# Shared expert in the mixture-of-experts phase: gate and up rows packed into one product, with half-partition handling on ScalarE, TensorE and VectorE, and the matching weight layout

A Trainium2 kernel in raw Bass, reviewed for correctness before it was run.

## The reference

~~~python
import numpy as np
import jax
import jax.numpy as jnp
def _softmax(x, axis=-1):
    return jax.nn.softmax(x, axis=axis)
def _gelu(x):
    return jax.nn.gelu(x, approximate=True)
def _silu(x):
    return jax.nn.silu(x)
def _sigmoid(x):
    return jax.nn.sigmoid(x)
def _layernorm(x, axis=-1, eps=1e-05):
    m = jnp.mean(x, axis=axis, keepdims=True)
    v = jnp.var(x, axis=axis, keepdims=True)
    return (x - m) / jnp.sqrt(v + eps)
def _scatter_add(tgt, idx, src, axis=0):
    return tgt.at[idx].add(src)
def _segment_sum(src, seg, n):
    return jax.ops.segment_sum(src, seg, n)
kernel_name = 'mk_hybrid_d1_jaxref_r8_85aea2'
def setup_inputs(seed: int=0):
    np.random.seed(seed)
    _w = jnp.asarray
    def _L0_attn_a_setup():
        import jax, jax.numpy as jnp
        import numpy as np
        B, S, E, H = (2, 256, 256, 16)
        D = E // H
        NEG = -1e+30
        def alibi_slopes(n_heads):
            return jnp.asarray(2.0 ** (-8.0 * np.arange(1, n_heads + 1) / n_heads), dtype=jnp.float32)
        key = jax.random.key(seed)
        ks = jax.random.split(key, 5)
        sc = 0.02
        return {'x': jax.random.normal(ks[0], (B, S, E), dtype=jnp.float32), 'Wq': jax.random.normal(ks[1], (E, E), dtype=jnp.float32) * sc, 'Wk': jax.random.normal(ks[2], (E, E), dtype=jnp.float32) * sc, 'Wv': jax.random.normal(ks[3], (E, E), dtype=jnp.float32) * sc, 'Wo': jax.random.normal(ks[4], (E, E), dtype=jnp.float32) * sc, 'bo': jnp.zeros((E,), dtype=jnp.float32)}
    _L0_attn_a_in = _L0_attn_a_setup()
    def _L0_attn_b_setup():
        import jax, jax.numpy as jnp
        import numpy as np
        B, S, D_IN = (2, 256, 256)
        D_OUT, DL, H = (256, 64, 16)
        DH = D_OUT // H
        key = jax.random.key(seed)
        ks = jax.random.split(key, 20)
        g = lambda k, shp: jax.random.normal(k, shp, dtype=jnp.float32) * 0.02
        return {'x': jax.random.normal(ks[0], (B, S, D_IN), dtype=jnp.float32), 'wq_w': g(ks[1], (D_IN, D_OUT)), 'wq_b': g(ks[2], (D_OUT,)), 'wk_w': g(ks[3], (D_IN, D_OUT)), 'wk_b': g(ks[4], (D_OUT,)), 'wkl_w': g(ks[5], (D_OUT, DL)), 'wkl_b': g(ks[6], (DL,)), 'wv_w': g(ks[7], (D_IN, D_OUT)), 'wv_b': g(ks[8], (D_OUT,)), 'wvl_w': g(ks[9], (D_OUT, DL)), 'wvl_b': g(ks[10], (DL,)), 'upk_w': g(ks[11], (H, DL, DH)), 'upk_b': g(ks[12], (H, DH)), 'upv_w': g(ks[13], (H, DL, DH)), 'upv_b': g(ks[14], (H, DH)), 'wo_w': g(ks[15], (D_OUT, D_OUT)), 'wo_b': g(ks[16], (D_OUT,))}
    _L0_attn_b_in = _L0_attn_b_setup()
    def _L0_ffn_setup():
        import jax, jax.numpy as jnp
        import numpy as np
        H = 256
        E = 64
        I = 64
        SI = 64
        TOP_K = 8
        B, T = (2, 64)
        key = jax.random.key(seed)
        ks = jax.random.split(key, 8)
        s = 0.02
        return {'h': jax.random.normal(ks[0], (B, T, H), jnp.float32), 'gate_w': jax.random.normal(ks[1], (E, H), jnp.float32) * s, 'gu_w': jax.random.normal(ks[2], (E, 2 * I, H), jnp.float32) * s, 'dp_w': jax.random.normal(ks[3], (E, H, I), jnp.float32) * s, 'sh_gate_w': jax.random.normal(ks[4], (SI, H), jnp.float32) * s, 'sh_up_w': jax.random.normal(ks[5], (SI, H), jnp.float32) * s, 'sh_down_w': jax.random.normal(ks[6], (H, SI), jnp.float32) * s, 'sh_gate1_w': jax.random.normal(ks[7], (1, H), jnp.float32) * s}
    _L0_ffn_in = _L0_ffn_setup()
    _d = {'L0_attn_a_x': _L0_attn_a_in['x'], 'L0_attn_a_Wq': _L0_attn_a_in['Wq'], 'L0_attn_a_Wk': _L0_attn_a_in['Wk'], 'L0_attn_a_Wv': _L0_attn_a_in['Wv'], 'L0_attn_a_Wo': _L0_attn_a_in['Wo'], 'L0_attn_a_bo': _L0_attn_a_in['bo'], 'L0_attn_b_wq_w': _L0_attn_b_in['wq_w'], 'L0_attn_b_wq_b': _L0_attn_b_in['wq_b'], 'L0_attn_b_wk_w': _L0_attn_b_in['wk_w'], 'L0_attn_b_wk_b': _L0_attn_b_in['wk_b'], 'L0_attn_b_wkl_w': _L0_attn_b_in['wkl_w'], 'L0_attn_b_wkl_b': _L0_attn_b_in['wkl_b'], 'L0_attn_b_wv_w': _L0_attn_b_in['wv_w'], 'L0_attn_b_wv_b': _L0_attn_b_in['wv_b'], 'L0_attn_b_wvl_w': _L0_attn_b_in['wvl_w'], 'L0_attn_b_wvl_b': _L0_attn_b_in['wvl_b'], 'L0_attn_b_upk_w': _L0_attn_b_in['upk_w'], 'L0_attn_b_upk_b': _L0_attn_b_in['upk_b'], 'L0_attn_b_upv_w': _L0_attn_b_in['upv_w'], 'L0_attn_b_upv_b': _L0_attn_b_in['upv_b'], 'L0_attn_b_wo_w': _L0_attn_b_in['wo_w'], 'L0_attn_b_wo_b': _L0_attn_b_in['wo_b'], 'L0_ffn_gate_w': _L0_ffn_in['gate_w'], 'L0_ffn_gu_w': _L0_ffn_in['gu_w'], 'L0_ffn_dp_w': _L0_ffn_in['dp_w'], 'L0_ffn_sh_gate_w': _L0_ffn_in['sh_gate_w'], 'L0_ffn_sh_up_w': _L0_ffn_in['sh_up_w'], 'L0_ffn_sh_down_w': _L0_ffn_in['sh_down_w'], 'L0_ffn_sh_gate1_w': _L0_ffn_in['sh_gate1_w']}
    _x0 = _d['L0_attn_a_x']
    _d['L0_attn_a_x'] = jax.random.normal(jax.random.fold_in(jax.random.key(seed), 1), (1, 2048, 256), dtype=_x0.dtype)
    del _x0
    return _d
def reference(L0_attn_a_x, L0_attn_a_Wq, L0_attn_a_Wk, L0_attn_a_Wv, L0_attn_a_Wo, L0_attn_a_bo, L0_attn_b_wq_w, L0_attn_b_wq_b, L0_attn_b_wk_w, L0_attn_b_wk_b, L0_attn_b_wkl_w, L0_attn_b_wkl_b, L0_attn_b_wv_w, L0_attn_b_wv_b, L0_attn_b_wvl_w, L0_attn_b_wvl_b, L0_attn_b_upk_w, L0_attn_b_upk_b, L0_attn_b_upv_w, L0_attn_b_upv_b, L0_attn_b_wo_w, L0_attn_b_wo_b, L0_ffn_gate_w, L0_ffn_gu_w, L0_ffn_dp_w, L0_ffn_sh_gate_w, L0_ffn_sh_up_w, L0_ffn_sh_down_w, L0_ffn_sh_gate1_w):
    def _L0_attn_a_ref(x, Wq, Wk, Wv, Wo, bo):
        import jax, jax.numpy as jnp
        import numpy as np
        B, S, E, H = (2, 256, 256, 16)
        D = E // H
        NEG = -1e+30
        def alibi_slopes(n_heads):
            return jnp.asarray(2.0 ** (-8.0 * np.arange(1, n_heads + 1) / n_heads), dtype=jnp.float32)
        b, s, e = x.shape
        q = (x @ Wq).reshape(b, s, H, D).transpose(0, 2, 1, 3)
        k = (x @ Wk).reshape(b, s, H, D).transpose(0, 2, 1, 3)
        v = (x @ Wv).reshape(b, s, H, D).transpose(0, 2, 1, 3)
        scores = jnp.einsum('bhqd,bhkd->bhqk', q, k)
        i = jnp.arange(s)[:, None]
        j = jnp.arange(s)[None, :]
        causal = j <= i
        scores = jnp.where(causal[None, None], scores, NEG)
        bias = alibi_slopes(H)[:, None, None] * (j - i).astype(jnp.float32)
        scores = scores + bias[None]
        scores = scores / jnp.sqrt(jnp.float32(D))
        w = jax.nn.softmax(scores, axis=-1)
        ctx = jnp.einsum('bhqk,bhkd->bqhd', w, v).reshape(b, s, e)
        return ctx @ Wo + bo
    def _L0_attn_b_ref(x, wq_w, wq_b, wk_w, wk_b, wkl_w, wkl_b, wv_w, wv_b, wvl_w, wvl_b, upk_w, upk_b, upv_w, upv_b, wo_w, wo_b):
        import jax, jax.numpy as jnp
        import numpy as np
        B, S, D_IN = (2, 256, 256)
        D_OUT, DL, H = (256, 64, 16)
        DH = D_OUT // H
        b, s, _ = x.shape
        k_lat = (x @ wk_w + wk_b) @ wkl_w + wkl_b
        v_lat = (x @ wv_w + wv_b) @ wvl_w + wvl_b
        q = (x @ wq_w + wq_b).reshape(b, s, H, DH).transpose(0, 2, 1, 3)
        k = jnp.einsum('bsl,hld->bhsd', k_lat, upk_w) + upk_b[None, :, None, :]
        v = jnp.einsum('bsl,hld->bhsd', v_lat, upv_w) + upv_b[None, :, None, :]
        scores = jnp.einsum('bhqd,bhkd->bhqk', q, k) / jnp.sqrt(jnp.float32(DH))
        causal = jnp.tril(jnp.ones((s, s), dtype=bool))
        scores = jnp.where(causal[None, None], scores, -jnp.inf)
        attn = jax.nn.softmax(scores, axis=-1)
        out = jnp.einsum('bhqk,bhkd->bhqd', attn, v)
        out = out.transpose(0, 2, 1, 3).reshape(b, s, D_OUT)
        return out @ wo_w + wo_b
    def _L0_ffn_ref(h, gate_w, gu_w, dp_w, sh_gate_w, sh_up_w, sh_down_w, sh_gate1_w):
        import jax, jax.numpy as jnp
        import numpy as np
        H = 256
        E = 64
        I = 64
        SI = 64
        TOP_K = 8
        B, T = (2, 64)
        Bb, Tt, Hh = h.shape
        x = h.reshape(Bb * Tt, Hh)
        N = x.shape[0]
        logits = x @ gate_w.T
        topv, topi = jax.lax.top_k(logits, TOP_K)
        rw = jax.nn.softmax(topv.astype(jnp.float32), axis=-1).astype(x.dtype)
        W = jnp.zeros((N, E), x.dtype).at[jnp.arange(N)[:, None], topi].set(rw)
        gu = jnp.einsum('nh,eih->nei', x, gu_w)
        gate, up = (gu[..., :I], gu[..., I:])
        inter = jax.nn.silu(gate) * up
        inter_w = inter * W[:, :, None]
        out = jnp.einsum('nei,ehi->nh', inter_w, dp_w)
        sh_inter = jax.nn.silu(x @ sh_gate_w.T) * (x @ sh_up_w.T)
        sh_out = sh_inter @ sh_down_w.T
        sh_g = jax.nn.sigmoid(x @ sh_gate1_w.T)
        out = out + sh_g * sh_out
        return out.reshape(Bb, Tt, Hh)
    x = L0_attn_a_x
    x = x + _L0_attn_a_ref(_layernorm(x, axis=-1), L0_attn_a_Wq, L0_attn_a_Wk, L0_attn_a_Wv, L0_attn_a_Wo, L0_attn_a_bo)
    x = x + _L0_ffn_ref(_layernorm(x, axis=-1), L0_ffn_gate_w, L0_ffn_gu_w, L0_ffn_dp_w, L0_ffn_sh_gate_w, L0_ffn_sh_up_w, L0_ffn_sh_down_w, L0_ffn_sh_gate1_w)
    x = x + _L0_attn_b_ref(_layernorm(x, axis=-1), L0_attn_b_wq_w, L0_attn_b_wq_b, L0_attn_b_wk_w, L0_attn_b_wk_b, L0_attn_b_wkl_w, L0_attn_b_wkl_b, L0_attn_b_wv_w, L0_attn_b_wv_b, L0_attn_b_wvl_w, L0_attn_b_wvl_b, L0_attn_b_upk_w, L0_attn_b_upk_b, L0_attn_b_upv_w, L0_attn_b_upv_b, L0_attn_b_wo_w, L0_attn_b_wo_b)
    x = x + _L0_ffn_ref(_layernorm(x, axis=-1), L0_ffn_gate_w, L0_ffn_gu_w, L0_ffn_dp_w, L0_ffn_sh_gate_w, L0_ffn_sh_up_w, L0_ffn_sh_down_w, L0_ffn_sh_gate1_w)
    return x
_drawn_inputs = setup_inputs
def setup_inputs(seed=0):
    import zlib
    import numpy as np
    out = dict(_drawn_inputs(seed))
    spreads = {'L0_attn_a_bo': (0.0, 0.1)}
    factors = {'L0_attn_a_Wq': 8.0,
     'L0_attn_a_Wk': 8.0,
     'L0_attn_a_Wv': 3.762,
     'L0_attn_a_Wo': 3.757,
     'L0_attn_b_wq_w': 8.0,
     'L0_attn_b_wq_b': 8.0,
     'L0_attn_b_wk_w': 8.0,
     'L0_attn_b_wk_b': 64.0,
     'L0_attn_b_wkl_w': 8.0,
     'L0_attn_b_wkl_b': 64.0,
     'L0_attn_b_wv_w': 8.0,
     'L0_attn_b_wv_b': 8.0,
     'L0_attn_b_wvl_w': 8.0,
     'L0_attn_b_wvl_b': 8.0,
     'L0_attn_b_upk_w': 8.0,
     'L0_attn_b_upk_b': 64.0,
     'L0_attn_b_upv_w': 8.0,
     'L0_attn_b_upv_b': 22.576,
     'L0_attn_b_wo_w': 8.0,
     'L0_attn_b_wo_b': 22.024,
     'L0_ffn_gate_w': 8.0,
     'L0_ffn_gu_w': 8.0,
     'L0_ffn_dp_w': 8.0,
     'L0_ffn_sh_gate_w': 6.824,
     'L0_ffn_sh_up_w': 6.871,
     'L0_ffn_sh_down_w': 6.846,
     'L0_ffn_sh_gate1_w': 8.0}
    for name, (base, spread) in spreads.items():
        noise = np.random.default_rng([zlib.crc32(name.encode()), seed]).standard_normal(out[name].shape)
        drawn = base * np.exp(spread * noise) if base else spread * noise
        out[name] = jnp.asarray(drawn.astype(out[name].dtype))
    for name, factor in factors.items():
        out[name] = (out[name] * factor).astype(out[name].dtype)
    return out
~~~

## The kernel before

This version passed the check below.

Parts that the change does not touch are left out, as marked.

~~~python
from contextlib import ExitStack
import numpy as np
import concourse.bass as bass
from concourse import mybir
F32 = mybir.dt.float32
F32R = mybir.dt.float32r
BF16 = mybir.dt.bfloat16
ALU = mybir.AluOpType
ACT = mybir.ActivationFunctionType
AX = mybir.AxisListType
P = 128
S = 2048
E = 256
T = S // P
KC = E // P
QB = 512
NB = S // QB
TPB = QB // P
H = 16
D = E // H
DL = 64
EPS = 1e-5
NEG = -1e30
VLOW = -3e38
Q_PARTS, K_PARTS = (0, 0, 1), (0, 1, 0)
PAIR = 2 * D
ROW_BIAS = len(Q_PARTS) * PAIR
ROW_MAX = ROW_BIAS + 2
ROWS = ROW_MAX + 4
GH = 4
G = H // GH
UP, DOWN = list(range(NB)), list(range(NB))[::-1]
BLOCKS = [(g, b) for g in range(G) for b in (UP if g < G - 1 else DOWN)]
NP = 3
FILL = 256
NSTAGE = 3
NMAX, NPV = 3, 1
NEXP = 64
EI = 64
TOPK = 8
GC = NEXP + 2
PAIRS = NEXP // 2
RT = T // 2
ROUTE_STEPS = RT + 10
EW = KC * 2 * P + E
FB = 1024
NFB = S // FB
W_COLS = {"q": E, "k": E, "v": E, "kl": 2 * DL, "vl": DL, "upk": E, "upv": E}
W_CHUNKS = {"q": KC, "k": KC, "v": KC, "kl": KC, "vl": KC, "upk": 1, "upv": 1}
W_OFF, NWB = {}, 0
# ... lines 51 to 53 left out
NWA = W_OFF["kl"]
W_ORDER = [["q", "k", "v"], ["k", "q", "kl", "upk", "v", "vl", "upv"]]
STAGED = ["Q0", "K0", "Q1", "K1"]
LOADS_AFTER = {"K0": "fresh", "Q1": 0, "K1": 1}
def core_plan():
    SIGNAL, ROWS_BACK, LOAD = 250, 7000, 12000
# ... lines 60 to 177 left out
def build(nc, A, parts="afbf"):
    plan = core_plan()
    ctx = ExitStack()
    with ctx:
        def sem(name):
            return ctx.enter_context(nc.semaphore(name))
        def tile(name, shape, dt=F32, stack=ctx):
            return stack.enter_context(nc.sbuf_tensor(f"{name}_t", shape, dt))
        exp_banks = [ctx.enter_context(nc.psum_tensor(f"exp_banks{i}", [P, 2, QB], F32)) for i in range(2)]
        max_banks = [ctx.enter_context(nc.psum_tensor(f"max_bank{i}", [P, QB], F32)) for i in range(NMAX)]
        pv_banks = [ctx.enter_context(nc.psum_tensor(f"pv_bank{i}", [P, QB], F32)) for i in range(NPV)]
        BANK = [exp_banks[0][:, 0, :], exp_banks[0][:, 1, :], exp_banks[1][:, 0, :], exp_banks[1][:, 1, :],
                *(bank[:, :] for bank in max_banks + pv_banks)]
        NBANK = len(BANK)
# ... lines 192 to 262 left out
        q_parts = nc.dram_tensor("q_parts", [2, E, S], F32).ap()
        k_parts = nc.dram_tensor("k_parts", [2, E, S], F32).ap()
        slope_parts = nc.dram_tensor("slope_parts", [2, H, S], F32).ap()
        zero_rows = nc.dram_tensor("zero_rows", [D, 2 * S], F32).ap()
        one_rows = nc.dram_tensor("one_rows", [2, S], F32).ap()
        max_rows = nc.dram_tensor("max_rows", [4, 2, S], F32).ap()
        route_rows = [nc.dram_tensor(f"route_rows{f}", [GC, S], F32).ap() for f in range(2)]
# ... lines 270 to 317 left out
        gu_product = sem("gu_product")
        silu_done = sem("silu_done")
        gated = sem("gated")
        weighted = sem("weighted")
        i_high = sem("i_high")
        i_split = sem("i_split")
        down_done = sem("down_done")
        moe_sums = sem("moe_sums")
        x_out = sem("x_out")
        STAGES = {("a", 0): [("T", 8), ("Q0", 4), ("K0", 4), ("V0", 4), ("Q1", 4), ("V1", 4), ("K1", 4),
# ... lines 328 to 331 left out
        WITH_HI = {"T", "Q0", "Q1", "K0", "K1", "VM", "VL", "KM", "KL"}
# ... lines 333 to 350 left out
        e_of = {}
        n = 0
        for layer in range(2):
            for g, b in BLOCKS:
                for j in range(TPB * (b + 1)):
                    e_of[layer, g, b, j] = n
                    n += 1
        mu_of = {}
        for item in plan:
            if item[0] in ("max", "turn", "ctx", "turn_ctx", "project"):
                mu_of[item] = len(mu_of)
        MU = len(mu_of)
        def block_no(layer, g, b):
            return layer * G * NB + BLOCKS.index((g, b))
        FRESH_LOADS, LOADS = 9, 10
        HU = 2 * (PAIRS + 1)
        def split_base(f, fb):
            return f * (1 + NFB * PAIRS) + 1 + fb * PAIRS
        W_BANK, F_BANK = (NBANK - 2, 2), 4
        def split_no(f, fb, pair):
            return split_base(f, fb) + pair + (fb > 0)
        def unit_base(f, fb):
            return (f * NFB + fb) * HU
        def turned(t, part, order=UP):
            return lambda i: t[:, part, i % KC, order[i // KC] * QB:(order[i // KC] + 1) * QB]
        def in_block(t, part):
            return lambda i: t[:, part, i // NB, (i % NB) * QB:(i % NB + 1) * QB]
        PROJECTIONS = [[name for name, _ in STAGES[phase] if name not in ("T", "core")]
                       for phase in (("a", 0), ("b", 1))]
        LAT_OF = {"VL": slice(0, DL), "KL": slice(DL, 2 * DL)}
        def in_lat(name, part):
# ... lines 382 to 384 left out
        def staged(layer, name, tiles):
            return lambda i: tiles[staged_no(layer, name, i) % NSTAGE][:, :]
        def bias_col(name, half=0, rows=slice(0, P)):
            return lambda i: bias_cols[rows, bias_of_col[name] + half + i // NB:bias_of_col[name] + half + i // NB + 1]
        block = ctx.enter_context(nc.Block())
        def experts_dma(sp, f, last, store):
            sp.wait_ge(max_free, (f + 1) * MU)
            def load_raw(fb, q, k, first=False):
                if not first:
                    sp.wait_ge(dn_split, split_base(f, fb) + q - 1)
                sp.dma_start(e_raw[k][:, :], A["experts"][q]).then_inc(raw_in[k], 16)
            def load_wide(fb, q, k, value):
                if value is not None:
                    sp.wait_ge(weighted, value)
                rows = route_rows[f][bass.ds(2 * q, 2), fb * FB:(fb + 1) * FB]
                sp.dma_start(wide[k][:, :],
                             rows.rearrange("e (o c) -> e o c", o=1).broadcast_to([2, EI, FB])).then_inc(wide_in[k], 16)
            for fb in range(NFB):
                at = unit_base(f, fb)
                for k in range(2):
                    load_raw(fb, k, k, first=(f == 0 and fb == 0))
                if fb == 0:
                    sp.dma_start(e_raw[2][:, :], A["experts"][PAIRS]).then_inc(raw_in[2], 16)
                sp.wait_ge(bank_free, first_unit["f", f, f"W{fb}"] + 2)
                tokens = slice(fb * FB, (fb + 1) * FB)
                sp.dma_start(route_rows[f][:, tokens], route_rows_sb[:, tokens]).then_inc(rows_out, 16)
                sp.wait_ge(rows_out, 16 * (2 * f + fb + 1))
                for k in range(2):
                    load_wide(fb, k, k, at - 2 * k if at else None)
                if fb and last:
                    for i in range(FB // QB):
                        sp.wait_ge(bank_free, first_unit["f", f, "F0"] + 2 * (i + 1))
                        store(i)
                with sp.Fori(1, PAIRS // 2) as i:
                    for k in range(2):
                        load_raw(fb, 2 * i + k, k)
# ... lines 421 to 423 left out
        def _(sp):
# ... lines 425 to 453 left out
            def attention(kind, layer):
# ... lines 455 to 510 left out
                for g, b in BLOCKS:
# ... lines 512 to 514 left out
                    for p in range(2):
                        for r, rows in ((ROW_MAX, neg_hi), (ROW_MAX + 2, neg_lo)):
                            sp.dma_start(Qp[s][r:r + 2, p, b * QB:(b + 1) * QB].bitcast(F32),
                                         rows[8 * p:8 * p + 8, n % 2, :].bitcast(F32)).then_inc(neg_in, 16)
                    sp.wait_ge(neg_in, 64 * (n + 1))
                    if (g, b) == (0, 1):
# ... lines 521 to 545 left out
        def experts_pool(pool, f):
            def split(k, cols, high, low, value):
                pool.tensor_tensor(e_hi[k][:, cols], e_raw[k][:, cols], ones[:, :].broadcast_to([P, cols.stop - cols.start]),
                                   ALU.mult).then_inc(high, 1)
                pool.wait_ge(high, value)
                pool.tensor_tensor(e_lo[k][:, cols], e_raw[k][:, cols], e_hi[k][:, cols].bitcast(F32), ALU.subtract)\
                    .then_inc(low, 1)
            GU, DN = slice(0, EW - E), slice(EW - E, EW)
            for fb in range(NFB):
                at, sb = unit_base(f, fb), split_base(f, fb)
                loads = (f * NFB + fb) * PAIRS // 2
                def pair(i, k, used, sb=sb):
                    pool.wait_ge(raw_in[k], 16 * (loads + 1 + i))
                    if used is not None:
                        pool.wait_ge(gu_product, used)
# ... lines 561 to 579 left out
        def _(pool):
# ... lines 581 to 596 left out
            def attention(kind, layer):
# ... lines 598 to 601 left out
                for name in W_ORDER[layer]:
                    cols = slice(W_OFF[name], W_OFF[name] + W_CHUNKS[name] * W_COLS[name])
                    pool.tensor_tensor(w_hi[:, cols], w_raw[:, cols], ones[:, :].broadcast_to([P, cols.stop - cols.start]),
                                       ALU.mult).then_inc(w_high, 1)
                    pool.wait_ge(w_high, w_ready(layer, name))
                    pool.tensor_tensor(w_lo[:, cols], w_raw[:, cols], w_hi[:, cols].bitcast(F32), ALU.subtract)\
                        .then_inc(w_split, 1)
                    if name == "kl":
# ... lines 610 to 617 left out
                if layer == 0:
                    pool.wait_ge(g_in, 16)
                    pool.tensor_copy(g_hi[:, :], g_raw[:, :]).then_inc(g_split, 1)
                    pool.wait_ge(g_split, 1)
                    pool.tensor_tensor(g_lo[:, :], g_raw[:, :], g_hi[:, :].bitcast(F32), ALU.subtract).then_inc(g_split, 1)
                pool.wait_ge(wpost_in, 16 * (layer + 1))
                wp = w_post_raw[:, :].rearrange("p (k e) -> p k e", k=KC)
                pool.tensor_copy(w_post[:, 0, :, :], wp).then_inc(wpost_split, 1)
                pool.wait_ge(wpost_split, 2 * layer + 1)
                pool.tensor_tensor(w_post[:, 1, :, :], wp, w_post[:, 0, :, :].bitcast(F32), ALU.subtract)\
                    .then_inc(wpost_split, 1)
                pool.wait_ge(consts_in, 48)
# ... lines 630 to 634 left out
            for kind, n in phases:
                if kind != "f":
                    attention(kind, n)
                else:
                    experts_pool(pool, n)
        def experts_act(act, f, high_parts):
            phase = ("f", f)
            high_parts(phase, "T", KC * NB, turned(xT, 0, order_of[phase]))
            def route_exps(half):
                tiles = slice(half * RT, (half + 1) * RT)
                act.wait_ge(route_step, ROUTE_STEPS * (2 * f + half) + 2)
                act.activation(route[:, tiles, :], route[:, tiles, :], ACT.Exp).then_inc(route_exp, 1)
            route_exps(0)
            for fb in range(NFB):
                at = unit_base(f, fb)
                def unit(v, s, first=False):
                    act.wait_ge(gu_product, at + v + 1)
                    if not first:
                        act.wait_ge(gated, at + v - 1)
                    act.activation(silu[s][:, :], BANK[2 * s], ACT.Silu).then_inc(silu_done, 1)
                    act.wait_ge(weighted, at + v + 1)
                    if not first:
                        act.wait_ge(down_done, at + v - 1)
                    act.activation(i_hi[s][:, :], inter[s][:, :], ACT.Copy).then_inc(i_high, 1)
                for v in range(4):
                    unit(v, v % 2, first=(at == 0 and v < 2))
                    if fb == 0 and v == 1:
                        route_exps(1)
                with act.Fori(1, PAIRS // 2) as i:
                    for r in range(4):
                        unit(4 * i + r, r % 2)
                for v in range(2 * PAIRS, HU):
                    unit(v, v % 2)
                act.wait_ge(down_done, at + HU)
                if fb:
                    act.wait_ge(product, first_unit["f", f, "F0"] + 4)
                for n in range(2 * KC):
                    act.activation(moe_out[:, n // 2, (n % 2) * QB:(n % 2 + 1) * QB], BANK[4 + n], ACT.Copy)\
                        .then_inc(moe_sums, 1)
        @block.scalar
        def _(act):
            def high_parts(phase, name, count, dst, bias=None, rows=slice(0, P)):
                for i in range(count):
                    u = first_unit[(*phase, name)] + i
                    act.wait_ge(product, u + 1)
                    if phase[0] != "f" and name in STAGED:
                        n = staged_no(phase[1], name, i)
                        if n >= NSTAGE:
                            act.wait_ge(part_out[n % NSTAGE], 32 * (n // NSTAGE))
                    bank = BANK[u % NBANK][rows, :]
                    if bias is None:
                        act.activation(dst(i), bank, ACT.Copy).then_inc(hi_done, 1)
                    else:
                        act.activation(dst(i), bank, ACT.Identity, bias=bias(i)).then_inc(hi_done, 1)
            def attention(kind, layer):
                phase = (kind, layer)
                high_parts(phase, "T", KC * NB, turned(xT, 0, order_of[phase]))
                if layer == 0:
                    act.wait_ge(consts_in, 48)
                    act.activation(slope_hi[:, :], slope_raw[:, :], ACT.Copy).then_inc(slopes_ready, 1)
                for name in PROJECTIONS[layer]:
                    if name in STAGED:
# ... lines 697 to 702 left out
                    else:
                        rows = LAT_OF[name]
                        high_parts(phase, name, NB, in_lat(name, 0), bias_col(name[0].lower() + "l", 0, rows), rows)
                act.wait_ge(product, first_unit[kind, layer, "core"])
                act.wait_ge(bank_free, first_unit[kind, layer, "core"])
                for item in plan:
# ... lines 709 to 717 left out
                    elif item[0] == "out":
# ... lines 719 to 721 left out
                        if n % (G * NB) >= 2:
                            before = BLOCKS[BLOCKS.index((g, b)) - 2]
                            act.wait_ge(max_product, layer * MU + mu_of["ctx", before[0], before[1]] + 1)
                        act.activation(sums[:, n % 2, :], pv_banks[n % NPV][:, :], ACT.Copy).then_inc(sums_out, 1)
                    elif item[0] == "turn_ctx":
                        mu = layer * MU + mu_of[item]
                        act.wait_ge(max_product, mu + 1)
                        act.activation(turned(contextT, 0)(item[1] * KC + item[2]), max_banks[mu % NMAX][:, :], ACT.Copy)\
                            .then_inc(ctx_high, 1)
            for kind, n in phases:
# ... lines 732 to 735 left out
        def experts_pe(pe, f, turn, bank_of, three_passes):
# ... lines 737 to 751 left out
            def turn_routes(half):
                if half == 0:
                    pe.wait_ge(bank_free, first_unit["f", f, "W0"])
                pe.wait_ge(route_step, ROUTE_STEPS * (2 * f + half + 1))
                for i in range(NB // 2):
                    bank = BANK[W_BANK[half] + i]
                    for t in range(TPB):
                        last = pe.transpose(bank[0:GC, t * P:(t + 1) * P], route[:, half * RT + i * TPB + t, :], ident[:, :])
                    last.then_inc(product, 1)
            def gate_up(fb, v, k, s, new_pair, split_value, first=False):
                if new_pair:
                    pe.wait_ge(gu_split, split_value)
                if not first:
                    pe.wait_ge(gated, unit_base(f, fb) + v - 1)
                tokens = slice(fb * FB + s * QB, fb * FB + (s + 1) * QB)
                for n in range(2):
                    last = three_passes(BANK[2 * s + n],
                                        lambda a, c: (e_hi, e_lo)[a][k][:, (2 * c + n) * P:(2 * c + n + 1) * P],
                                        lambda a, c: xT[:, a, c, tokens], KC)
                last.then_inc(gu_product, 1)
            pe.wait_ge(bank_free, first_unit["f", f, "W0"])
            for v in range(2):
                gate_up(0, v, 0, v, v == 0, split_no(f, 0, 0), first=True)
            turn_routes(0)
            for fb in range(NFB):
                at, sb = unit_base(f, fb), split_base(f, fb)
                def down(v, k, s, new_pair, split_value, start=False, stop=False):
                    if new_pair:
                        pe.wait_ge(dn_split, split_value)
                    pe.wait_ge(i_split, at + v + 1)
                    for m in range(KC):
                        cols = slice(EW - E + m * P, EW - E + (m + 1) * P)
                        last = three_passes(BANK[4 + 2 * m + s], lambda a, c: (e_hi, e_lo)[a][k][:, cols],
                                            lambda a, c: (i_hi, i_lo)[a][s][:, :], 1, start, stop)
                    last.then_inc(down_done, 1)
                def four(i, first=False, last=False):
                    for r in range(4):
                        k, pair = (1, 2 * i + 1) if r < 2 else (0, 2 * i + 2)
                        if last and r >= 2:
                            gate_up(fb, 4 * i + r + 2, 2, r % 2, False, None)
                        else:
                            gate_up(fb, 4 * i + r + 2, k, r % 2, r % 2 == 0,
                                    split_no(f, fb, 1) if first and r < 2 else sb + pair + 1)
                        down(4 * i + r, r // 2, r % 2, r % 2 == 0,
                             split_no(f, fb, r // 2) if first else sb + 2 * i + r // 2 + 1, start=first and r < 2)
                four(0, first=True)
                with pe.Fori(1, PAIRS // 2 - 1) as i:
                    four(i)
                four(PAIRS // 2 - 1, last=True)
                for v in range(2 * PAIRS, HU):
                    down(v, 2, v % 2, False, None, stop=True)
                if fb == 0:
                    turn_routes(1)
                    for v in range(2):
                        if v == 1:
                            pe.wait_ge(bank_free, first_unit["f", f, "W1"] + 2)
                        gate_up(1, v, 0, v, v == 0, split_no(f, 1, 0))
                pe.wait_ge(moe_sums, 4 * (f * NFB + fb + 1))
                for i in range(FB // P // 2):
                    bank = BANK[F_BANK + i]
                    for n in range(2 * KC):
                        t, m = 2 * i + n // 2, n % 2
                        last = pe.transpose(bank[:, n * P:(n + 1) * P], moe_out[:, m, t * P:(t + 1) * P], ident[:, :])
                    last.then_inc(product, 1)
            pe.wait_ge(bank_free, first_unit["f", f, "F1"] + 4)
        @block.tensor
        def _(pe):
            def bank_of(u):
                if u >= NBANK:
                    pe.wait_ge(bank_free, u - NBANK + 1)
                return BANK[u % NBANK]
            def three_passes(out, stationary, moving, chunks, start=True, stop=True):
                order = [(k, a, c) for k in range(chunks) for a, c in ((0, 0), (0, 1), (1, 0))]
                for n, (k, a, c) in enumerate(order):
# ... lines 826 to 828 left out
            def turn(phase):
                for i in range(KC * NB):
# ... lines 831 to 835 left out
                    last.then_inc(product, 1)
            def features(phase, name, w, src, halves, chunks=KC, first=False):
                pe.wait_ge(w_split, w_ready(phase[1], w))
                for i in range(len(halves) * NB):
                    m, b = halves[i // NB], i % NB
                    bank = bank_of(first_unit[(*phase, name)] + i)
                    if first and i < NB:
                        pe.wait_ge(bank_free, first_unit[(*phase, "T")] + KC * (order_of[phase].index(b) + 1))
                    three_passes(bank, lambda a, k: weight((w_hi, w_lo)[a], w, k, slice(m * P, (m + 1) * P)),
                                 lambda c, k: src(c, k, slice(b * QB, (b + 1) * QB)), chunks).then_inc(product, 1)
            def latent(phase, name, w, since):
                pe.wait_ge(w_split, w_ready(phase[1], w))
                pe.wait_ge(bank_free, first_unit[(*phase, since)] + 2 * NB)
                for b in range(NB):
                    bank = bank_of(first_unit[(*phase, name)] + b)
                    three_passes(bank[0:W_COLS[w], :], lambda a, k: weight((w_hi, w_lo)[a], w, k, slice(0, W_COLS[w])),
                                 lambda c, k: mid[:, c, k, b * QB:(b + 1) * QB], KC).then_inc(product, 1)
            def token_pair(bank, pair, stationary, moving, chunks):
# ... lines 854 to 980 left out
        def experts_dve(dve, f, statistics, normalise, low_parts):
            phase = ("f", f)
            low_parts(phase, "T", KC * NB, turned(xT, 0, order_of[phase]), turned(xT, 1, order_of[phase]))
            for i in range(NB):
                u = first_unit["f", f, "R"] + i
                dve.wait_ge(product, u + 1)
                dve.tensor_copy(route_rows_sb[:, i * QB:(i + 1) * QB], BANK[u % NBANK][0:GC, :]).then_inc(bank_free, 1)
            for i in range(NB):
                u = first_unit["f", f, "RT"] + i
                dve.wait_ge(product, u + 1)
                dve.tensor_copy(logits[:, i * TPB:(i + 1) * TPB, :],
                                BANK[u % NBANK].rearrange("p (t c) -> p t c", t=TPB)[:, :, 0:GC]).then_inc(bank_free, 1)
            dve.wait_ge(bank_free, first_unit["f", f, "RT"] + NB)
            def routing_parts(half):
                tiles = slice(half * RT, (half + 1) * RT)
                return (tiles, ROUTE_STEPS * (2 * f + half), logits[:, tiles, 0:NEXP], route[:, tiles, 0:NEXP],
                        chosen[:, tiles, :])
            def top_experts(half):
# ... lines 999 to 1001 left out
                dve.wait_ge(top_done, RT * (2 * f + half + 1))
                dve.tensor_tensor(weight, logit, top[:, tiles, 0:1].broadcast_to([P, RT, NEXP]), ALU.subtract)\
                    .then_inc(route_step, 1)
                dve.tensor_scalar(route[:, tiles, NEXP:GC], logits[:, tiles, NEXP:GC], -1.0, None, ALU.mult)\
                    .then_inc(route_step, 1)
                for t in range(tiles.start, tiles.stop):
                    dve.match_replace(out=chosen[:, t, :], in_to_replace=top[:, t, :], in_values=logits[:, t, 0:NEXP],
                                      imm_value=VLOW).then_inc(route_step, 1)
            def routing(half):
# ... lines 1011 to 1014 left out
                dve.wait_ge(route_step, step + 3 + RT)
                dve.tensor_tensor(weight, weight, picked, ALU.mult).then_inc(route_step, 1)
                dve.wait_ge(route_step, step + 4 + RT)
                dve.tensor_reduce(route_sum[:, tiles], weight, AX.X, ALU.add).then_inc(route_step, 1)
                dve.wait_ge(route_step, step + 5 + RT)
                dve.reciprocal(route_inv[:, tiles], route_sum[:, tiles]).then_inc(route_step, 1)
                gate = route[:, tiles, NEXP:NEXP + 1]
                dve.tensor_scalar(gate, gate, 1.0, None, ALU.add).then_inc(route_step, 1)
                dve.wait_ge(route_step, step + 7 + RT)
                inv = route_inv[:, tiles].rearrange("p (t o) -> p t o", o=1).broadcast_to([P, RT, NEXP])
                dve.tensor_tensor(weight, weight, inv, ALU.mult).then_inc(route_step, 1)
                dve.reciprocal(gate, gate).then_inc(route_step, 1)
                dve.memset(route[:, tiles, NEXP + 1:GC], 0.0).then_inc(route_step, 1)
            def rows_out_of_psum(half):
                for i in range(NB // 2):
                    u = first_unit["f", f, f"W{half}"] + i
                    dve.wait_ge(product, u + 1)
                    cols = slice(half * FB + i * QB, half * FB + (i + 1) * QB)
                    dve.tensor_copy(route_rows_sb[:, cols], BANK[W_BANK[half] + i][0:GC, :]).then_inc(bank_free, 1)
            top_experts(0)
            routing(0)
            rows_out_of_psum(0)
            for fb in range(NFB):
                at = unit_base(f, fb)
                loads = [(f * NFB + fb) * (PAIRS // 2 + 1), (f * NFB + fb) * PAIRS // 2]
                def unit(v, s, k, load, first=False):
                    dve.wait_ge(silu_done, at + v + 1)
                    if not first:
                        dve.wait_ge(i_split, at + v - 1)
                    dve.tensor_tensor(inter[s][:, :], BANK[2 * s + 1], silu[s][:, :], ALU.mult).then_inc(gated, 1)
                    if s == 0:
                        dve.wait_ge(wide_in[k], 16 * load)
                    dve.wait_ge(gated, at + v + 1)
                    dve.tensor_tensor(inter[s][:, :], inter[s][:, :], wide[k][:, s * QB:(s + 1) * QB], ALU.mult)\
                        .then_inc(weighted, 1)
                    dve.wait_ge(i_high, at + v + 1)
                    if not first:
                        dve.wait_ge(down_done, at + v - 1)
                    dve.tensor_tensor(i_lo[s][:, :], inter[s][:, :], i_hi[s][:, :].bitcast(F32), ALU.subtract)\
                        .then_inc(i_split, 1)
                for v in range(4):
                    unit(v, v % 2, v // 2, loads[v // 2] + 1, first=(at == 0 and v < 2))
                    if fb == 0 and v == 1:
                        top_experts(1)
                    elif fb == 0 and v == 3:
                        routing(1)
                    elif fb == 1 and v % 2:
                        normalise(phase, v // 2)
                with dve.Fori(1, PAIRS // 2) as i:
                    for r in range(4):
                        unit(4 * i + r, r % 2, r // 2, loads[r // 2] + 1 + i)
                for v in range(2 * PAIRS, HU):
                    unit(v, v % 2, 0, loads[0] + PAIRS // 2 + 1)
                if fb == 0:
                    rows_out_of_psum(1)
                for i in range(FB // P // 2):
                    u = first_unit["f", f, f"F{fb}"] + i
                    dve.wait_ge(product, u + 1)
                    t = fb * FB // P + 2 * i
                    dve.tensor_tensor(x[:, t:t + 2, :], BANK[F_BANK + i].rearrange("p (t e) -> p t e", t=2),
                                      x[:, t:t + 2, :], ALU.add).then_inc(bank_free, 1)
                for b in range(fb * FB // QB, (fb + 1) * FB // QB):
                    dve.wait_ge(bank_free, first_unit["f", f, f"F{fb}"] + 2 * (b - fb * FB // QB) + 2)
                    statistics(phase, b)
                    if fb == 1:
                        normalise(phase, b)
        @block.vector
        def _(dve):
# ... lines 1083 to 1091 left out
            def normalise(phase, b):
                n = norm_of.get(phase, -1) + 1
                if n < len(phases):
                    dve.wait_ge(rstd_done, n * NB + order_of[phases[n]].index(b) + 1)
                    for t in range(b * TPB, (b + 1) * TPB):
                        dve.tensor_scalar(xn[:, t, :], x[:, t, :], mean_var[:, t, 0:1], rstd[:, t:t + 1],
                                          ALU.subtract, ALU.mult).then_inc(xn_done, 1)
            def low_parts(phase, name, count, hi, lo, bias=None, rows=slice(0, P)):
                for i in range(count):
                    u = first_unit[(*phase, name)] + i
                    dve.wait_ge(hi_done, first_hi[(*phase, name)] + i + 1)
                    bank = BANK[u % NBANK][rows, :]
                    if bias is None:
                        dve.tensor_tensor(lo(i), bank, hi(i).bitcast(F32), ALU.subtract).then_inc(bank_free, 1)
                    else:
                        dve.scalar_tensor_tensor(out=lo(i), in0=bank, scalar=bias(i), in1=hi(i).bitcast(F32),
                                                 op0=ALU.add, op1=ALU.subtract).then_inc(bank_free, 1)
            def attention(kind, layer):
                phase = (kind, layer)
                def values_out(first, at):
                    for i in range(NB):
                        dve.wait_ge(product, first + i + 1)
                        for t in range(2):
                            bank = BANK[(first + i) % NBANK][:, t * E:(t + 1) * E].rearrange("p (h d) -> p h d", h=H)
                            dst = values[:, 2 * (at + i) + t, :, 0:D]
                            if layer == 0:
# ... lines 1118 to 1145 left out
                for item in plan:
                    if item[0] == "max":
# ... lines 1148 to 1168 left out
                        if t % TPB == TPB - 1 and h == GH - 1 and c == b:
# ... lines 1170 to 1174 left out
                            dve.tensor_reduce(neg_max[:, slot, :, :], chunk_max[:, slot, :, :, 0:b + 1], AX.X, ALU.max,
                                              negate=True).then_inc(neg_done, 1)
                    elif item[0] == "turn":
                        _, g, b = item
# ... lines 1179 to 1188 left out
                    elif item[0] == "ctx":
# ... lines 1190 to 1200 left out
                        dve.tensor_tensor(out.rearrange("p t (h d) -> p t h d", h=GH),
                                          bank[:, :, 0:D].rearrange("p (t h) d -> p t h d", h=GH),
                                          inv.broadcast_to([P, TPB, GH, D]), ALU.mult).then_inc(max_free, 1)
                    elif item[0] == "turn_ctx":
                        _, b, k = item
# ... lines 1206 to 1208 left out
                        dve.tensor_tensor(turned(contextT, 1)(i), max_banks[mu % NMAX][:, :],
                                          turned(contextT, 0)(i).bitcast(F32), ALU.subtract).then_inc(max_free, 1)
                    elif item[0] == "project":
                        i = item[1]
# ... lines 1213 to 1231 left out
_INPUTS = ("x", "w_a", "w_a_post", "w_b", "w_b_post", "bias_cols", "bias_rows", "slopes", "router", "experts")
def lay_out(L):
    def chunks(w):
        return w.reshape(KC, P, -1).transpose(1, 0, 2).reshape(P, -1)
    def top(w):
        return np.concatenate([w, np.zeros_like(w)], 0)
    def bottom(w):
        return np.concatenate([np.zeros_like(w), w], 0)
    a = {k[len("L0_attn_a_"):]: np.asarray(v) for k, v in L.items() if k.startswith("L0_attn_a_")}
    b = {k[len("L0_attn_b_"):]: np.asarray(v) for k, v in L.items() if k.startswith("L0_attn_b_")}
    f = {k[len("L0_ffn_"):]: np.asarray(v) for k, v in L.items() if k.startswith("L0_ffn_")}
    up = {n: b[f"up{n}_w"].transpose(1, 0, 2).reshape(DL, E) for n in "kv"}
    w_a = np.concatenate([chunks(a["Wq"]), chunks(a["Wk"]), chunks(a["Wv"])], 1)
    w_b = np.concatenate([chunks(b["wq_w"]), chunks(b["wk_w"]), chunks(b["wv_w"]), chunks(bottom(b["wkl_w"].T).T),
                          chunks(b["wvl_w"]), bottom(up["k"]), top(up["v"])], 1)
    bias_cols = np.stack([b["wq_b"][0:P], b["wq_b"][P:E], b["wk_b"][0:P], b["wk_b"][P:E], b["wv_b"][0:P], b["wv_b"][P:E],
                          b["upk_b"].reshape(E)[0:P], b["upk_b"].reshape(E)[P:E], bottom(b["wkl_b"]), top(b["wvl_b"])], 1)
    bias_rows = np.stack([a["bo"], b["wo_b"], b["upv_b"].reshape(E)])
    slope = (2.0 ** (-8.0 * np.arange(1, H + 1) / H)).astype(np.float32)
    slope = slope.reshape(G, GH // 2, 2).transpose(0, 2, 1).reshape(H)
    slopes = slope[:, None] * (np.arange(S) - S // 2).astype(np.float32)[None, :]
    router = chunks(np.concatenate([f["gate_w"], f["sh_gate1_w"], np.zeros_like(f["sh_gate1_w"])], 0).T)
    pad = np.zeros((1, EI, E), np.float32)
    gate = np.concatenate([f["gu_w"][:, 0:EI], f["sh_gate_w"][None], pad], 0)
    upw = np.concatenate([f["gu_w"][:, EI:], f["sh_up_w"][None], pad], 0)
    down = np.concatenate([f["dp_w"].transpose(0, 2, 1), f["sh_down_w"].T[None], pad], 0)
    gu = np.stack([gate.reshape(PAIRS + 1, P, KC, P), upw.reshape(PAIRS + 1, P, KC, P)], 0)
    gu = gu.transpose(1, 4, 3, 0, 2).reshape(PAIRS + 1, P, KC * 2 * P)
    experts = np.concatenate([gu, down.reshape(PAIRS + 1, P, E)], 2)
    return {"x": a["x"].reshape(S, E), "w_a": w_a, "w_a_post": chunks(a["Wo"]), "w_b": w_b, "w_b_post": chunks(b["wo_w"]),
            "bias_cols": bias_cols, "bias_rows": bias_rows, "slopes": slopes.reshape(P, -1), "router": router,
            "experts": experts}
def kernel(**inputs):
    import concourse.bacc as bacc
    from concourse.bass_utils import run_bass_kernel_spmd
    nc = bacc.Bacc("TRN2", target_bir_lowering=False, num_devices=1)
    laid = lay_out(inputs)
    arrays, aps = {}, {}
    for name in _INPUTS:
        array = np.ascontiguousarray(laid[name])
        arrays[f"in_{name}"] = array
        aps[name] = nc.dram_tensor(f"in_{name}", array.shape, mybir.dt.from_np(array.dtype), kind="ExternalInput").ap()
    aps["out"] = nc.dram_tensor("result", (S, E), F32, kind="ExternalOutput").ap()
# ... lines 1275 to 1278 left out
~~~

## The change

The 33rd pair of the expert loop holds the shared expert beside a zero pad, so its gate and up products each fill only half of a PSUM bank. The change puts the shared gate weights in rows 0-63 and the shared up weights in rows 64-127 of one stationary block, so a single product per token block replaces two. ScalarE applies SiLU to partitions 0-63, and VectorE multiplies it by the up half read from partitions 64-127 of the same bank. The remaining elementwise steps run on 64 partitions, and the down product still contracts over 128 with zero weights in the lower half.

~~~diff
--- before.py
+++ after.py
@@ -362,8 +362,9 @@
         MU = len(mu_of)
         def block_no(layer, g, b):
             return layer * G * NB + BLOCKS.index((g, b))
         FRESH_LOADS, LOADS = 9, 10
+        SHARED = 2
         HU = 2 * (PAIRS + 1)
         def split_base(f, fb):
             return f * (1 + NFB * PAIRS) + 1 + fb * PAIRS
         W_BANK, F_BANK = (NBANK - 2, 2), 4
@@ -646,26 +647,26 @@
                 act.activation(route[:, tiles, :], route[:, tiles, :], ACT.Exp).then_inc(route_exp, 1)
             route_exps(0)
             for fb in range(NFB):
                 at = unit_base(f, fb)
-                def unit(v, s, first=False):
+                def unit(v, s, first=False, rows=slice(0, P)):
                     act.wait_ge(gu_product, at + v + 1)
                     if not first:
                         act.wait_ge(gated, at + v - 1)
-                    act.activation(silu[s][:, :], BANK[2 * s], ACT.Silu).then_inc(silu_done, 1)
+                    act.activation(silu[s][rows, :], BANK[2 * s][rows, :], ACT.Silu).then_inc(silu_done, 1)
                     act.wait_ge(weighted, at + v + 1)
                     if not first:
                         act.wait_ge(down_done, at + v - 1)
-                    act.activation(i_hi[s][:, :], inter[s][:, :], ACT.Copy).then_inc(i_high, 1)
+                    act.activation(i_hi[s][rows, :], inter[s][rows, :], ACT.Copy).then_inc(i_high, 1)
                 for v in range(4):
                     unit(v, v % 2, first=(at == 0 and v < 2))
                     if fb == 0 and v == 1:
                         route_exps(1)
                 with act.Fori(1, PAIRS // 2) as i:
                     for r in range(4):
                         unit(4 * i + r, r % 2)
                 for v in range(2 * PAIRS, HU):
-                    unit(v, v % 2)
+                    unit(v, v % 2, rows=slice(0, EI))
                 act.wait_ge(down_done, at + HU)
                 if fb:
                     act.wait_ge(product, first_unit["f", f, "F0"] + 4)
                 for n in range(2 * KC):
@@ -763,9 +764,9 @@
                     pe.wait_ge(gu_split, split_value)
                 if not first:
                     pe.wait_ge(gated, unit_base(f, fb) + v - 1)
                 tokens = slice(fb * FB + s * QB, fb * FB + (s + 1) * QB)
-                for n in range(2):
+                for n in range(1 if k == SHARED else 2):
                     last = three_passes(BANK[2 * s + n],
                                         lambda a, c: (e_hi, e_lo)[a][k][:, (2 * c + n) * P:(2 * c + n + 1) * P],
                                         lambda a, c: xT[:, a, c, tokens], KC)
                 last.then_inc(gu_product, 1)
@@ -787,9 +788,9 @@
                 def four(i, first=False, last=False):
                     for r in range(4):
                         k, pair = (1, 2 * i + 1) if r < 2 else (0, 2 * i + 2)
                         if last and r >= 2:
-                            gate_up(fb, 4 * i + r + 2, 2, r % 2, False, None)
+                            gate_up(fb, 4 * i + r + 2, SHARED, r % 2, False, None)
                         else:
                             gate_up(fb, 4 * i + r + 2, k, r % 2, r % 2 == 0,
                                     split_no(f, fb, 1) if first and r < 2 else sb + pair + 1)
                         down(4 * i + r, r // 2, r % 2, r % 2 == 0,
@@ -798,9 +799,9 @@
                 with pe.Fori(1, PAIRS // 2 - 1) as i:
                     four(i)
                 four(PAIRS // 2 - 1, last=True)
                 for v in range(2 * PAIRS, HU):
-                    down(v, 2, v % 2, False, None, stop=True)
+                    down(v, SHARED, v % 2, False, None, stop=True)
                 if fb == 0:
                     turn_routes(1)
                     for v in range(2):
                         if v == 1:
@@ -1036,22 +1037,24 @@
             rows_out_of_psum(0)
             for fb in range(NFB):
                 at = unit_base(f, fb)
                 loads = [(f * NFB + fb) * (PAIRS // 2 + 1), (f * NFB + fb) * PAIRS // 2]
-                def unit(v, s, k, load, first=False):
+                def unit(v, s, k, load, first=False, shared=False):
+                    rows = slice(0, EI) if shared else slice(0, P)
+                    up = BANK[2 * s][EI:P, :] if shared else BANK[2 * s + 1]
                     dve.wait_ge(silu_done, at + v + 1)
                     if not first:
                         dve.wait_ge(i_split, at + v - 1)
-                    dve.tensor_tensor(inter[s][:, :], BANK[2 * s + 1], silu[s][:, :], ALU.mult).then_inc(gated, 1)
+                    dve.tensor_tensor(inter[s][rows, :], up, silu[s][rows, :], ALU.mult).then_inc(gated, 1)
                     if s == 0:
                         dve.wait_ge(wide_in[k], 16 * load)
                     dve.wait_ge(gated, at + v + 1)
-                    dve.tensor_tensor(inter[s][:, :], inter[s][:, :], wide[k][:, s * QB:(s + 1) * QB], ALU.mult)\
+                    dve.tensor_tensor(inter[s][rows, :], inter[s][rows, :], wide[k][rows, s * QB:(s + 1) * QB], ALU.mult)\
                         .then_inc(weighted, 1)
                     dve.wait_ge(i_high, at + v + 1)
                     if not first:
                         dve.wait_ge(down_done, at + v - 1)
-                    dve.tensor_tensor(i_lo[s][:, :], inter[s][:, :], i_hi[s][:, :].bitcast(F32), ALU.subtract)\
+                    dve.tensor_tensor(i_lo[s][rows, :], inter[s][rows, :], i_hi[s][rows, :].bitcast(F32), ALU.subtract)\
                         .then_inc(i_split, 1)
                 for v in range(4):
                     unit(v, v % 2, v // 2, loads[v // 2] + 1, first=(at == 0 and v < 2))
                     if fb == 0 and v == 1:
@@ -1063,9 +1066,9 @@
                 with dve.Fori(1, PAIRS // 2) as i:
                     for r in range(4):
                         unit(4 * i + r, r % 2, r // 2, loads[r // 2] + 1 + i)
                 for v in range(2 * PAIRS, HU):
-                    unit(v, v % 2, 0, loads[0] + PAIRS // 2 + 1)
+                    unit(v, v % 2, 0, loads[0] + PAIRS // 2 + 1, shared=True)
                 if fb == 0:
                     rows_out_of_psum(1)
                 for i in range(FB // P // 2):
                     u = first_unit["f", f, f"F{fb}"] + i
@@ -1251,10 +1254,10 @@
     slope = slope.reshape(G, GH // 2, 2).transpose(0, 2, 1).reshape(H)
     slopes = slope[:, None] * (np.arange(S) - S // 2).astype(np.float32)[None, :]
     router = chunks(np.concatenate([f["gate_w"], f["sh_gate1_w"], np.zeros_like(f["sh_gate1_w"])], 0).T)
     pad = np.zeros((1, EI, E), np.float32)
-    gate = np.concatenate([f["gu_w"][:, 0:EI], f["sh_gate_w"][None], pad], 0)
-    upw = np.concatenate([f["gu_w"][:, EI:], f["sh_up_w"][None], pad], 0)
+    gate = np.concatenate([f["gu_w"][:, 0:EI], f["sh_gate_w"][None], f["sh_up_w"][None]], 0)
+    upw = np.concatenate([f["gu_w"][:, EI:], pad, pad], 0)
     down = np.concatenate([f["dp_w"].transpose(0, 2, 1), f["sh_down_w"].T[None], pad], 0)
     gu = np.stack([gate.reshape(PAIRS + 1, P, KC, P), upw.reshape(PAIRS + 1, P, KC, P)], 0)
     gu = gu.transpose(1, 4, 3, 0, 2).reshape(PAIRS + 1, P, KC * 2 * P)
     experts = np.concatenate([gu, down.reshape(PAIRS + 1, P, E)], 2)
~~~

## The check

The check is the build for the chip, then a run in the instruction-level simulator with its race detector on. The run must end, and the outputs must be finite and agree with the reference within bounds. The ways it can end:

A. it passes
B. a data race: two accesses to the same memory (SBUF, PSUM or DRAM) that nothing orders, a PSUM bank conflict among them
C. a semaphore race: a wait that different increments can meet, or an increment or clear that is not ordered with a wait and can change what the wait sees
D. deadlock or hang: instructions wait on each other for ever, whether the build finds the cycle, the simulator stops, or the run times out
E. NaN or inf turns up in an output or on the way
F. wrong values: finite, but they differ from the reference by more than the check allows
G. a read of memory that was never written or still holds another tile's data, or an access out of bounds
H. the build refuses the kernel: no space, an operand or instruction that the hardware rules do not allow, or a check of the builder such as low-precision accumulation
I. the chip stops the program with an error

## The review, before the run

**Layout.** `gate` is now 64 experts, `sh_gate_w`, then `sh_up_w`; `upw` ends in two pads. Both keep 66 blocks of [64, 256], so `reshape(PAIRS + 1, P, KC, P)` still holds. Pair 32 then has gate in rows 0-63 and up in rows 64-127 of the n = 0 columns `(2 * c + n) * P`. `gate_up` with `range(1 if k == SHARED else 2)` reads exactly those columns. `k` is always a Python integer, and only `four(PAIRS // 2 - 1, last=True)` passes 2, for v = 64 and 65. The output still covers all 128 partitions of `BANK[2 * s]`.

**Semaphore counts.** Each unit still raises `gu_product`, `silu_done`, `gated`, `weighted`, `i_high`, `i_split` and `down_done` once. `last.then_inc(gu_product, 1)` follows the last matmul whether n runs once or twice. HU stays 66, so every base and loop wait keeps its value, the Pool waits on `gu_product` included.

**BANK[2s], now read by two engines.** VectorE reads partitions 64-127 only after `dve.wait_ge(silu_done, at + v + 1)`, so ScalarE has finished with the bank. A PSUM collision between the two is therefore excluded.

The next PE write is ordered too:
- In the loop, `gate_up` for v + 2 waits for `gated` at v + 1, and that increment sits on the VectorE read.
- Across token blocks, `gate_up(1, 0, ...)` waits for `gated` = 65, which covers v = 64 on BANK[0].
- `turn_routes(1)` writes BANK[2] and BANK[3] after `down(65)`, which waited for `i_split` = at + 66. VectorE raises that after its read of BANK[2] for v = 65.

BANK[2s + 1] keeps older data in the shared units, and nothing reads it there.

**Stale lower halves.** `i_hi[s]` and `i_lo[s]` are rewritten only in rows 0-63, while `down` reads all 128. Rows 64-127 hold units 62 and 63, which are finite and already ordered before PE. The matching rows of `e_hi[2]` and `e_lo[2]` are zero, because `down` ends in `pad` and Pool forms 0 * 1 and 0 - 0. The contribution is exactly 0, with no unwritten byte and no NaN. The next full write to `i_hi[0]` waits for `down_done` at v - 1, as before.

**Other SBUF buffers.** `silu[s]` is rewritten after `gated` of v - 2, and `inter[s]` after `i_split` of v - 2. `wide[k]` rows 0-63 carry route row 64, the sigmoid gate. Row 65, set to zero, is no longer read by the weight multiply of the shared units.

**Operand rules: the least trusted place.** `dve.tensor_tensor(inter[s][rows, :], up, silu[s][rows, :], ALU.mult)` has one input at PSUM partition 64, while the SBUF input and output start at 0. The Trainium skill's page "VectorE: DVE Perf Modes" says the back end compares start partitions among SBUF inputs only, and its hang condition needs two SBUF tensor inputs in different quadrants. Neither applies with one PSUM input. The skill's page "PSUM — Partial Sum Buffer" allows one PSUM tensor input per VectorE instruction, and there is one. The start 64 with 64 partitions falls on a quadrant boundary, and each operand is [64, 512]. Slicing a `BANK` entry by partitions is already done in `high_parts`, with rows 64-127 for the K latent. What remains is a stricter builder rule that this code does not reveal.

**fp32r.** `i_hi` and `i_lo` are written by the same instructions as before on fewer partitions; partial-row producers already exist for the latents.

**Numerics.** Each shared gate and up element has the same three-pass sum over the same chunks as before. SiLU, gating and the high/low split are unchanged, so the result should match the earlier version.

**Reuse over phases.** `e_raw[2]` is loaded and split as before, once per expert phase. For f = 1 the `first=True` path relies on `bank_free`, which VectorE raises well after its unit-65 read.

Chances: A 90%, B 2%, C 1%, D 1%, E 1%, F 1%, G 1%, H 3%, I 0%.

Forecast: A

## The result

The version passed the check.

## Which parts matter

Each of these was run through the same check:

- the change without its part at lines 654 to 658 (from `act.activation(silu[s][:, :], BANK[2 * s], ACT.Silu).then_inc(silu_don`) of the kernel before: passed the check
- the change without its part at lines 1044 to 1048 (from `dve.tensor_tensor(inter[s][:, :], BANK[2 * s + 1], silu[s][:, :], ALU.`) of the kernel before: gave wrong values ("output 0 (1, 2048, 256): relative error 1.273e+00 (under 2e-2 is asked for); farthest at (0, 664, 180): -71.41226196289062 for 64.33983612060547")

## Why

**The up half.** The shared units now take the up factor from the lower half of the bank with the gate: `up = BANK[2 * s][EI:P, :] if shared else BANK[2 * s + 1]`. The layout agrees with this, since `gate` ends in `sh_gate_w` and then `sh_up_w`, so pair 32 puts up in partitions 64-127.

The run without the edits at lines 1044 to 1048 decides how much this matters. It gave wrong values, with a relative error of 1.273 against 2e-2.

By the code, `gate_up` with `k == SHARED` writes only `BANK[2 * s]`, so `BANK[2 * s + 1]` still holds the up product of v = 62 or v = 63. Those units belong to pair 31. The shared gate in rows 0-63 was therefore multiplied by expert 62's up values. They are finite, written and ordered, so only the comparison with the reference caught them.

That run undid two edits together. The weight multiply at line 1048 differs only in rows 64-127 of `inter[s]`, which the narrowed later steps do not read. Line 1044 therefore accounts for the error; this split was not run.

**The bank shared by two engines.** ScalarE reads partitions 0-63 of `BANK[2 * s]` and VectorE reads partitions 64-127. VectorE first passes `dve.wait_ge(silu_done, at + v + 1)`.

- The increment of `gated` sits on the VectorE read, so it also stands for the ScalarE read.
- At the block boundary `gate_up(1, 0, ...)` waits for 65 increments of `gated`, the last of which is v = 64 on BANK[0].
- The routes written into BANK[2] and BANK[3] follow `down(65)`, which waited for `i_split` at 66, raised after the VectorE read of v = 65.

**Counts.** `last.then_inc(gu_product, 1)` stands after the loop over n, so one product or two raise it once. An increment inside that loop would have given the shared units one and the others two, and waits such as `at + v + 1` would have passed early (not run).

**The unused half of `down`.** `down` still reads all 128 rows of `i_hi[s]` and `i_lo[s]`. Rows 64-127 hold finite values of v = 62 and v = 63, and `down` in `lay_out` ends in `pad`, so their weights are zero. Putting data in that pad, or leaving those rows unwritten, would have broken it (not run).

**The ScalarE edits.** Without them the check also passed. Full-width SiLU then writes values into `silu[s]` rows 64-127 that the narrowed VectorE step does not read. Full-width Copy stores the rows of `inter[s]` that VectorE left unchanged, so `i_hi[s]` gets the same bytes again. For correctness this narrowing is optional. The run does not test the zero weights against other contents.

**The operands.** One PSUM input starts at partition 64, while the SBUF input and the output start at 0. The pass shows that the build and the simulator accept this and give the right values.

**Not settled.** No time was measured, and the VectorE narrowing of the subtract and of the weight multiply was not run on its own.

## On a chip

The pass leaves open how the chip runs a VectorE instruction whose PSUM input starts at partition 64 while its SBUF input and output start at 0. The Trainium skill's page "VectorE: DVE Perf Modes" limits the known hang to instructions with two SBUF inputs in different quadrants, so its model predicts at most a held start here. The page calls that a model, and nothing shown measures this form on a chip.

## The review in hindsight

The forecast was right. The step that decided it was tracing which bank holds the up product once `range(1 if k == SHARED else 2)` skips n = 1. The review wrote "BANK[2s + 1] keeps older data in the shared units, and nothing reads it there." The run without the VectorE part shows what that condition is worth: when something does read it, the values are finite and wrong.

The review also named the mixed start partitions as the place to trust least. It argued from the skill's rules (one PSUM input per instruction, start partitions compared among SBUF inputs only, a hang that needs two SBUF inputs) and left open a stricter builder rule. The build refused nothing.

The review did not ask which of the narrowed operations are needed. The question could be answered from the code: with VectorE narrowed, nothing uses `silu[s]` rows 64-127 and `inter[s]` rows 64-127 do not change, so ScalarE could stay full width. This is an omission and did not affect the forecast.

## What to carry to other kernels

When two products are packed into one bank, find every reader of the bank that is no longer written: its old contents may be finite and ordered, and then neither the race detector nor a check for NaN need speak, as the 1.273 error shows. When an operation is narrowed to some partitions, ask for each engine whether a later step uses the other rows; here ScalarE could stay full width, while the source of VectorE's up factor had to change. Where waits count one increment per unit, check that the semaphore increment stays outside a loop whose length has become conditional.
